# A change to a kernel

A Trainium2 kernel in Tile for eight cores. Each change is traced through the code before it is run; then its result is given, and at the end why.

## The inputs

From the reference program:

~~~python
kernel_name = 'mk_audio_tower_d1_tok_audfeat1024_r4_b118d9'
~~~

The reference program's inputs, by name, type and shape, before any split over the cores:

~~~text
x: bfloat16 [64, 80, 125]
L0_tok_W: bfloat16 [640, 256]
L0_tok_b: bfloat16 [256]
L0_tok_gamma: bfloat16 [256]
L0_tok_beta: bfloat16 [256]
L0_attn_w_q: bfloat16 [256, 256]
L0_attn_w_k: bfloat16 [256, 256]
L0_attn_w_v: bfloat16 [256, 256]
L0_attn_w_o: bfloat16 [256, 256]
L0_ffn_gate_w: bfloat16 [8, 256]
L0_ffn_gate_b: bfloat16 [8]
L0_ffn_w1: bfloat16 [8, 256, 1024]
L0_ffn_b1: bfloat16 [8, 1024]
L0_ffn_w2: bfloat16 [8, 1024, 256]
L0_ffn_b2: bfloat16 [8, 256]
~~~

## The kernel

This version passes the check below.

~~~python
import numpy as np
import concourse.bass as bass
from concourse import mybir
F32 = mybir.dt.float32
BF16 = mybir.dt.bfloat16
FP16 = mybir.dt.float16
ALU = mybir.AluOpType
ACT = mybir.ActivationFunctionType
AX = mybir.AxisListType
P = 128
D = 256
NE = 8
H = 1024
NB = 4
S = 30
EPS = 1e-5
RMAGIC = 1536.0
def input_shard_spec():
    return {"x": (("core_a", "core_b", "hbm"), None, None)}
def _consts():
    c = np.zeros((P, 128 + 128 + 8), np.float32)
    for p in range(P):
        for q in range(P):
            if p // 32 == q // 32 and p % 32 < S:
                c[p, q] = 1.0 / S
    c[:, 128:256] = np.eye(P)
    for p in range(P):
        c[p, 256] = 1.0 if (p // 16) % 2 == 0 else 0.0
        c[p, 257] = 1.0 if (p // 16) % 2 == 1 else 0.0
        c[p, 258 + p // 32] = 1.0 if p % 32 < S else 0.0
    return c
def kernel(tc, ins, outs):
    nc = tc.nc
    out = outs[0]
    V, A, G, T, SP = nc.vector, nc.scalar, nc.gpsimd, nc.tensor, nc.sync
    ctab = nc.inline_tensor(_consts(), "ctab")
    with (
        tc.sbuf_pool(name="cst", bufs=1) as cst,
        tc.sbuf_pool(name="wk", bufs=2) as wk,
        tc.sbuf_pool(name="sm", bufs=2) as sm,
        tc.sbuf_pool(name="hp", bufs=3) as hp,
        tc.psum_pool(name="ps", bufs=4) as ps,
    ):
        A.preload_act_table_set("natural_log_exp_and_others")
        xs = []
        for c in range(2):
            xt = cst.tile([80, NB + 1, 128], BF16, name=f"x{c}")
            V.memset(xt[:, 0:NB, 125:128], 0.0)
            V.memset(xt[:, NB, 0:8], 0.0)
            SP.dma_start(
                xt[:, 0:NB, 0:125],
                ins["x"][c * NB:(c + 1) * NB].rearrange("b m t -> m b t"),
            )
            xs.append(xt)
        wt = cst.tile([80, 8, D], BF16, name="wt")
        A.dma_start(wt[:], ins["L0_tok_W"].rearrange("(m f) d -> m f d", f=8))
        brow = cst.tile([1, D], BF16, name="brow")
        A.dma_start(brow[:], ins["L0_tok_b"][None, :])
        ct = cst.tile([P, 264], F32, name="ct")
        A.dma_start(ct[:], ctab[:, :])
        gam = cst.tile([P, D], BF16, name="gam")
        bet = cst.tile([P, D], BF16, name="bet")
        G.dma_start(gam[:], ins["L0_tok_gamma"][None, :].broadcast_to([P, D]))
        G.dma_start(bet[:], ins["L0_tok_beta"][None, :].broadcast_to([P, D]))
        wall = cst.tile([P, 4, 2, D], BF16, name="wall")
        for i, n in enumerate("qkvo"):
            SP.dma_start(wall[:, i], ins[f"L0_attn_w_{n}"].rearrange("(o p) i -> p o i", p=P))
        gw = cst.tile([NE, D], BF16, name="gw")
        G.dma_start(gw[:], ins["L0_ffn_gate_w"][:, :])
        gb = cst.tile([1, NE], BF16, name="gb")
        G.dma_start(gb[:], ins["L0_ffn_gate_b"][None, :])
        b1r = cst.tile([64, P], BF16, name="b1r")
        G.dma_start(b1r[:], ins["L0_ffn_b1"].rearrange("e (m p) -> (e m) p", p=P))
        b2r = cst.tile([NE, D], BF16, name="b2r")
        G.dma_start(b2r[:], ins["L0_ffn_b2"][:, :])
        w1s, w2s = [], []
        for e in range(NE):
            w1t = cst.tile([P, 2, H], BF16, name=f"w1_{e}")
            SP.dma_start(w1t[:], ins["L0_ffn_w1"][e].rearrange("(k p) h -> p k h", p=P))
            w2t = cst.tile([P, 8, D], BF16, name=f"w2_{e}")
            SP.dma_start(w2t[:], ins["L0_ffn_w2"][e].rearrange("(m p) o -> p m o", p=P))
            w1s.append(w1t)
            w2s.append(w2t)
        ones = cst.tile([1, P], BF16, name="ones")
        V.memset(ones[:], 1.0)
        onesf = cst.tile([P, P], F32, name="onesf")
        V.memset(onesf[:], 1.0)
        epst = cst.tile([P, 1], F32, name="epst")
        V.memset(epst[:], EPS)
        blk = ct[:, 0:128]
        idf = ct[:, 128:256]
        idb = cst.tile([P, P], BF16, name="idb")
        V.tensor_copy(idb[:], idf)
        asum = cst.tile([P, 4], F32, name="asum")
        for i in range(4):
            if i < 2:
                V.tensor_reduce(asum[:, i:i + 1], wall[:, i], AX.XY, ALU.add, apply_absolute_value=True)
            else:
                junk = wk.tile([P, 2, D], BF16, name="junk")
                A.activation(junk[:], wall[:, i], ACT.Abs, accum_out=asum[:, i:i + 1])
        psm = ps.tile([P, 4], F32, tag="mm", name="psm")
        T.matmul(psm[:], onesf[:], asum[:], start=True, stop=True)
        wm = cst.tile([P, 4], F32, name="wm")
        V.tensor_scalar(wm[:], psm[:], 1.0 / (D * D), 1e-5, ALU.mult, ALU.max)
        thr = cst.tile([P, 4], F32, name="thr")
        V.tensor_scalar(thr[:], wm[:], 0.5, None, ALU.mult)
        nthr = cst.tile([P, 4], F32, name="nthr")
        V.tensor_scalar(nthr[:], wm[:], -0.5, None, ALU.mult)
        qks = cst.tile([P, 1], F32, name="qks")
        V.tensor_scalar(qks[:], wm[:, 0:1], wm[:, 1:2], 0.25, ALU.mult, ALU.mult)
        wT = []
        for i in range(4):
            neg = wk.tile([P, 2 * D], BF16, name="neg")
            V.tensor_scalar(neg[:], wall[:, i].rearrange("p a b -> p (a b)"), nthr[:, i:i + 1], None, ALU.is_lt)
            ter = wk.tile([P, 2, D], BF16, name="ter")
            V.scalar_tensor_tensor(ter[:].rearrange("p a b -> p (a b)"), wall[:, i].rearrange("p a b -> p (a b)"),
                                   thr[:, i:i + 1], neg[:], ALU.is_gt, ALU.subtract)
            pt = ps.tile([P, 2, D], BF16, tag="mm", name="pt")
            for k in range(2):
                for o in range(2):
                    T.transpose(pt[:, k, o * P:(o + 1) * P], ter[:, o, k * P:(k + 1) * P], idb[:])
            wtt = cst.tile([P, 2, D], BF16, name=f"wT{i}")
            A.copy(wtt[:], pt[:])
            wT.append(wtt)
        gwT = cst.tile([P, 2, NE], BF16, name="gwT")
        pg = ps.tile([P, 2, NE], BF16, tag="mm", name="pg")
        for k in range(2):
            T.transpose(pg[:, k], gw[:, k * P:(k + 1) * P], idb[:NE, :NE])
        A.copy(gwT[:], pg[:])
        b1T = cst.tile([P, 64], F32, name="b1T")
        pb = ps.tile([P, 64], BF16, tag="mm", name="pb")
        T.transpose(pb[:], b1r[:], idb[:64, :64])
        A.copy(b1T[:], pb[:])
        def rsq(dst, src, scale=-0.5):
            ln = sm.tile([P, 1], F32, name="ln")
            A.activation(ln[:], src, ACT.Ln, bias=epst[:])
            A.activation(dst, ln[:], ACT.Exp, scale=scale)
        def quantize(cen, rb, cmax, c):
            am = sm.tile([P, 1], F32, name="am")
            V.tensor_scalar(am[:], cmax, rb, 1e-5, ALU.mult, ALU.max)
            rc = sm.tile([P, 1], F32, name="rc")
            V.reciprocal(rc[:], am[:])
            qs = sm.tile([P, 1], F32, name="qs")
            V.tensor_scalar(qs[:], rc[:], rb, 127.0, ALU.mult, ALU.mult)
            dq = sm.tile([P, 1], F32, name="dq")
            V.tensor_scalar(dq[:], am[:], 1.0 / 127.0, None, ALU.mult)
            qi = wk.tile([P, D], FP16, name="qi")
            V.tensor_scalar(qi[:], cen, qs[:], RMAGIC, ALU.mult, ALU.add)
            y = wk.tile([P, D], BF16, name="y")
            V.tensor_scalar(y[:], qi[:], RMAGIC, dq[:], ALU.subtract, ALU.mult)
            return y
        hs, KT2, QT, vms = [], [], [], []
        for c in range(2):
            p0 = ps.tile([P, D], F32, tag="mm", name="p0")
            T.matmul(p0[:], ones[:], brow[:], start=True, stop=False)
            for f in range(8):
                lh = xs[c][:].rearrange("m b t -> m (b t)")[:, f:f + 512:4]
                T.matmul(p0[:], lh, wt[:, f], start=False, stop=(f == 7))
            st = sm.tile([P, 6], F32, name="st")
            V.bn_stats(st[:], p0[:])
            mv = sm.tile([P, 2], F32, name="mv")
            V.bn_aggr(mv[:], st[:])
            r0 = sm.tile([P, 1], F32, name="r0")
            rsq(r0[:], mv[:, 1:2])
            t0 = wk.tile([P, D], F32, name="t0")
            V.scalar_tensor_tensor(t0[:], p0[:], mv[:, 0:1], gam[:], ALU.subtract, ALU.mult)
            h = cst.tile([P, D], F32, name=f"h{c}")
            V.scalar_tensor_tensor(h[:], t0[:], r0[:], bet[:], ALU.mult, ALU.add)
            hs.append(h)
            st2 = sm.tile([P, 6], F32, name="st2")
            V.bn_stats(st2[:], h[:])
            mv2 = sm.tile([P, 2], F32, name="mv2")
            V.bn_aggr(mv2[:], st2[:])
            r2 = sm.tile([P, 1], F32, name="r2")
            rsq(r2[:], mv2[:, 1:2])
            cen = wk.tile([P, D], F32, name="cen")
            V.tensor_scalar(cen[:], h[:], mv2[:, 0:1], None, ALU.subtract)
            cmax = sm.tile([P, 1], F32, name="cmax")
            V.tensor_reduce(cmax[:], cen[:], AX.X, ALU.max, apply_absolute_value=True)
            rat = sm.tile([P, 1], F32, name="rat")
            V.tensor_scalar(rat[:], mv2[:, 1:2], r2[:], r2[:], ALU.mult, ALU.mult)
            pv = ps.tile([P, 1], F32, tag="mm", name="pv")
            T.matmul(pv[:], blk, rat[:], start=True, stop=True)
            rb = sm.tile([P, 1], F32, name="rb")
            rsq(rb[:], pv[:])
            s1 = sm.tile([P, 1], F32, name="s1")
            V.tensor_scalar(s1[:], rb[:], r2[:], None, ALU.mult)
            y = quantize(cen[:], s1[:], cmax[:], c)
            pt = ps.tile([P, 2, P], BF16, tag="mm", name="pt2")
            for k in range(2):
                T.transpose(pt[:, k], y[:, k * P:(k + 1) * P], idb[:])
            yT = wk.tile([P, 2, P], BF16, name="yT")
            A.copy(yT[:], pt[:])
            pk = ps.tile([P, 2, P], F32, tag="mm", name="pk")
            pq = ps.tile([P, 2, P], F32, tag="mm", name="pq")
            for pp, w in ((pk, 1), (pq, 0)):
                for j in range(2):
                    for k in range(2):
                        T.matmul(pp[:, j], wT[w][:, k, j * P:(j + 1) * P], yT[:, k], start=(k == 0), stop=(k == 1))
            kt = wk.tile([P, 2, 2, P], BF16, name="kt")
            V.tensor_scalar(kt[:, 0], pk[:], ct[:, 256:257], None, ALU.mult)
            A.activation(kt[:, 1], pk[:], ACT.Copy, scale=ct[:, 257:258])
            qt = wk.tile([P, 2, P], BF16, name="qt")
            A.copy(qt[:], pq[:])
            KT2.append(kt)
            QT.append(qt)
            pvv = ps.tile([P, D], F32, tag="mm", name="pvv")
            for k in range(2):
                T.matmul(pvv[:], yT[:, k], wT[2][:, k], start=(k == 0), stop=(k == 1))
            vm = wk.tile([P, NB, 16, 17], BF16, name="vm")
            vb = wk.tile([P, 16, 17], BF16, name="vb")
            G.memset(vb[:, :, 16:17], 1.0)
            A.copy(vb[:, :, 0:16], pvv[:].rearrange("p (h d) -> p h d", h=16))
            for b in range(NB):
                G.tensor_scalar(vm[:, b], vb[:], ct[:, 258 + b:259 + b], None, ALU.mult)
            vms.append(vm)
        xnT = cst.tile([P, 2, 2, P], BF16, name="xnT")
        accs, gates = [], []
        with tc.psum_pool(name="psc", bufs=1) as psc:
            sc_ps = []
            for c in range(2):
                sc = psc.tile([P, 4, 512], F32, name="sc")
                for g in range(4):
                    for b in range(NB):
                        for j in range(2):
                            T.matmul(
                                sc[32 * b:32 * b + 32, g, j * 64:j * 64 + 60].rearrange("p (i k) -> p i k", i=2),
                                QT[c][32 * g:32 * g + 32, j, 32 * b:32 * b + 32],
                                KT2[c][32 * g:32 * g + 32, :, j, 32 * b:32 * b + S],
                                start=True, stop=True, tile_position=(32 * g, 32 * b),
                            )
                sv = sc[:, :, 0:128].rearrange("p g (j x) -> p g j x", j=2)[:, :, :, 0:60].rearrange(
                    "p g j (i k) -> p g j i k", i=2)
                mx = wk.tile([P, 4, 2, 2], F32, name="mx")
                sub = wk.tile([P, 4, 2, 2, 32], BF16, name="sub")
                if c == 0 or c == 1:
                    G.memset(sub[:], 0.0)
                for j in range(2):
                    V.tensor_reduce(mx[:, :, j], sv[:, :, j], AX.X, ALU.max)
                    V.tensor_tensor(sub[:, :, j, :, 0:S], sv[:, :, j],
                                    mx[:, :, j].unsqueeze(3).broadcast_to([P, 4, 2, S]), ALU.subtract)
                pe = wk.tile([P, 16, 32], BF16, name="pe")
                A.activation(pe[:], sub[:].rearrange("p g j i k -> p (g j i) k"), ACT.Exp, scale=qks[:])
                pT = wk.tile([P, 16, 32], BF16, name="pT")
                V.transpose(pT[:].rearrange("p h k -> p (h k)"), pe[:].rearrange("p h k -> p (h k)"))
                po = ps.tile([P, 16, 17], F32, tag="mm", name="po")
                for g in range(4):
                    for j in range(2):
                        for i in range(2):
                            hh = j * 8 + g * 2 + i
                            sl = g * 4 + j * 2 + i
                            for b in range(NB):
                                T.matmul(po[32 * b:32 * b + 32, hh], pT[:, sl], vms[c][:, b, hh],
                                         start=True, stop=True, tile_position=(0, 32 * b))
                ri = sm.tile([P, 16], F32, name="ri")
                V.reciprocal(ri[:], po[:, :, 16])
                rim = sm.tile([P, 16], F32, name="rim")
                V.tensor_scalar(rim[:], ri[:], wm[:, 2:3], None, ALU.mult)
                o = wk.tile([P, D], F32, name="o")
                V.tensor_tensor(o[:].rearrange("p (h d) -> p h d", h=16), po[:, :, 0:16],
                                rim[:].unsqueeze(2).broadcast_to([P, 16, 16]), ALU.mult)
                st = sm.tile([P, 6], F32, name="sto")
                V.bn_stats(st[:], o[:])
                mv = sm.tile([P, 2], F32, name="mvo")
                V.bn_aggr(mv[:], st[:])
                me = sm.tile([P, 2], F32, name="me")
                V.tensor_copy(me[:, 0:1], mv[:, 0:1])
                V.tensor_scalar(me[:, 1:2], mv[:, 0:1], mv[:, 0:1], mv[:, 1:2], ALU.mult, ALU.add)
                pv = ps.tile([P, 2], F32, tag="mm", name="pvo")
                T.matmul(pv[:], blk, me[:], start=True, stop=True)
                mb = sm.tile([P, 2], F32, name="mb")
                V.tensor_copy(mb[:], pv[:])
                vb_ = sm.tile([P, 1], F32, name="vb_")
                nm2 = sm.tile([P, 1], F32, name="nm2")
                V.tensor_scalar(nm2[:], mb[:, 0:1], mb[:, 0:1], None, ALU.mult)
                V.tensor_scalar(vb_[:], mb[:, 1:2], nm2[:], 0.0, ALU.subtract, ALU.max)
                rb = sm.tile([P, 1], F32, name="rbo")
                rsq(rb[:], vb_[:])
                cen = wk.tile([P, D], F32, name="ceno")
                V.tensor_scalar(cen[:], o[:], mb[:, 0:1], None, ALU.subtract)
                cmax = sm.tile([P, 1], F32, name="cmaxo")
                V.tensor_reduce(cmax[:], cen[:], AX.X, ALU.max, apply_absolute_value=True)
                y = quantize(cen[:], rb[:], cmax[:], c)
                pt = ps.tile([P, 2, P], BF16, tag="mm", name="pt3")
                for k in range(2):
                    T.transpose(pt[:, k], y[:, k * P:(k + 1) * P], idb[:])
                yT = wk.tile([P, 2, P], BF16, name="yTo")
                A.copy(yT[:], pt[:])
                pw = ps.tile([P, D], F32, tag="mm", name="pw")
                for k in range(2):
                    T.matmul(pw[:], yT[:, k], wT[3][:, k], start=(k == 0), stop=(k == 1))
                h2 = cst.tile([P, D], F32, name=f"hh{c}")
                V.scalar_tensor_tensor(h2[:], pw[:], wm[:, 3:4], hs[c][:], ALU.mult, ALU.add)
                st = sm.tile([P, 6], F32, name="st3")
                V.bn_stats(st[:], h2[:])
                mv = sm.tile([P, 2], F32, name="mv3")
                V.bn_aggr(mv[:], st[:])
                r3 = sm.tile([P, 1], F32, name="r3")
                rsq(r3[:], mv[:, 1:2])
                xn = wk.tile([P, D], BF16, name="xn")
                V.tensor_scalar(xn[:], h2[:], mv[:, 0:1], r3[:], ALU.subtract, ALU.mult)
                pt = ps.tile([P, 2, P], BF16, tag="mm", name="pt4")
                for k in range(2):
                    T.transpose(pt[:, k], xn[:, k * P:(k + 1) * P], idb[:])
                A.copy(xnT[:, :, c], pt[:])
                pl = ps.tile([P, NE], F32, tag="mm", name="pl")
                T.matmul(pl[:], ones[:], gb[:], start=True, stop=False)
                for k in range(2):
                    T.matmul(pl[:], xnT[:, k, c], gwT[:, k], start=False, stop=(k == 1))
                m8 = sm.tile([P, 8], F32, name="m8")
                V.max(m8[:], pl[:])
                nm = sm.tile([P, 1], F32, name="nm")
                V.tensor_scalar(nm[:], m8[:, 0:1], -1.0, None, ALU.mult)
                ex = sm.tile([P, NE], F32, name="ex")
                es = sm.tile([P, 1], F32, name="es")
                A.activation(ex[:], pl[:], ACT.Exp, bias=nm[:], accum_out=es[:])
                er = sm.tile([P, 1], F32, name="er")
                V.reciprocal(er[:], es[:])
                mk = sm.tile([P, NE], F32, name="mk")
                V.tensor_scalar(mk[:], pl[:], m8[:, 1:2], er[:], ALU.is_ge, ALU.mult)
                gt = cst.tile([P, NE], F32, name=f"gt{c}")
                V.tensor_tensor(gt[:], mk[:], ex[:], ALU.mult)
                gates.append(gt)
                pgt = ps.tile([NE, P], F32, tag="mm", name="pgt")
                T.transpose(pgt[:], gt[:], idf)
                gT = wk.tile([NE, P], BF16, name="gT")
                A.copy(gT[:], pgt[:])
                pb2 = ps.tile([P, D], F32, tag="mm", name="pb2")
                T.matmul(pb2[:], gT[:], b2r[:], start=True, stop=True)
                ac = cst.tile([P, D], F32, name=f"acc{c}")
                V.tensor_tensor(ac[:], pb2[:], h2[:], ALU.add)
                accs.append(ac)
        mine = cst.tile([P, 2, D], BF16, name="mine")
        hbufs = []
        for i in range(3):
            hb = cst.tile([P, 8, 8, 32], BF16, name=f"hb{i}")
            G.memset(hb[:].rearrange("p a b c -> p (a b) c")[:, :, S:32], 0.0)
            hbufs.append(hb)
        xv = xnT[:].rearrange("p k c (b t) -> p k (c b) t", t=32)[:, :, :, 0:S]
        with tc.psum_pool(name="psh", bufs=4, reuse_waits="tile") as psh:
            for e in range(NE):
                hb = hbufs[e % 3]
                for m2 in range(4):
                    ph = psh.tile([P, 2, 240], F32, name="ph")
                    for mm in range(2):
                        m = m2 * 2 + mm
                        for k in range(2):
                            T.matmul(ph[:, mm].rearrange("p (b t) -> p b t", t=S),
                                     w1s[e][:, k, m * P:(m + 1) * P], xv[:, k], start=(k == 0), stop=(k == 1))
                    for mm in range(2):
                        m = m2 * 2 + mm
                        dst = hb[:, m, :, 0:S]
                        src = ph[:, mm].rearrange("p (b t) -> p b t", t=S)
                        bia = b1T[:, e * 8 + m:e * 8 + m + 1]
                        if mm == 0:
                            A.activation(dst, src, ACT.Relu, bias=bia)
                        else:
                            V.tensor_scalar(dst, src, bia, 0.0, ALU.add, ALU.max)
                for c in range(2):
                    py = ps.tile([P, D], F32, tag="mm", name="py")
                    for m in range(8):
                        T.matmul(py[:], hb[:, m, 4 * c:4 * c + 4].rearrange("p b t -> p (b t)"),
                                 w2s[e][:, m], start=(m == 0), stop=(m == 7))
                    dst = accs[c][:] if e < NE - 1 else mine[:, c]
                    V.scalar_tensor_tensor(dst, py[:], gates[c][:, e:e + 1], accs[c][:], ALU.mult, ALU.add)
        every = cst.tile([P, 8, 2 * D], BF16, name="every")
        with tc.collective(replica_groups=[list(range(8))], shared_outs=[every[:]], sems=1) as cc:
            (recv,) = cc.sems
            inc = cc.remote_dma_broadcast_einops(every[:], mine[:].rearrange("p c d -> p (c d)"),
                                                 remote_sem=recv, repeat="R p f -> S p R f")
            cc.wait_inc(recv, inc, acquire=[every[:]])
        ov = out.rearrange("(r c b) q d -> b q r c d", r=8, c=2)
        for b in range(NB):
            eng = SP if b % 2 == 0 else A
            eng.dma_start(ov[b], every[32 * b:32 * b + S].rearrange("q r (c d) -> q r c d", c=2))
~~~

## The check

Each version is built for the chip and then run in the instruction-level simulator with its race detector on. The run must end, and the outputs must be finite and agree with the reference within bounds. A version can fail by a data race, a semaphore race, a deadlock, NaN or inf, wrong values, a read of memory that it has not written, or a refusal by the build. The simulator fills memory that was never written with NaN and refuses most reads of bytes that still belong to an earlier tile. Tile gives a tile its slot at its first write; tiles of one tag take their slots in the order in which the code first writes them, while other ready work may be reordered; a deadlock over slots is found when the kernel is built.

## Change 1, to the kernel above

~~~diff
--- before.py
+++ after.py
@@ -15,14 +15,16 @@
 S = 30
 EPS = 1e-5
 RMAGIC = 1536.0
+NCT = 392
 def input_shard_spec():
     return {"x": (("core_a", "core_b", "hbm"), None, None)}
 def _consts():
-    c = np.zeros((P, 128 + 128 + 8), np.float32)
+    c = np.zeros((P, NCT), np.float32)
     for p in range(P):
         for q in range(P):
             if p // 32 == q // 32 and p % 32 < S:
                 c[p, q] = 1.0 / S
+                c[p, 264 + q] = 1.0
     c[:, 128:256] = np.eye(P)
     for p in range(P):
         c[p, 256] = 1.0 if (p // 16) % 2 == 0 else 0.0
@@ -37,299 +39,321 @@
     with (
         tc.sbuf_pool(name="cst", bufs=1) as cst,
         tc.sbuf_pool(name="wk", bufs=2) as wk,
-        tc.sbuf_pool(name="sm", bufs=2) as sm,
+        tc.sbuf_pool(name="sm", bufs=10) as sm,
         tc.sbuf_pool(name="hp", bufs=3) as hp,
-        tc.psum_pool(name="ps", bufs=4) as ps,
+        tc.psum_pool(name="ps", bufs=1) as ps,
     ):
         A.preload_act_table_set("natural_log_exp_and_others")
-        xs = []
+        xs = [cst.tile([80, NB + 1, 128], BF16, name=f"x{c}") for c in range(2)]
         for c in range(2):
-            xt = cst.tile([80, NB + 1, 128], BF16, name=f"x{c}")
-            V.memset(xt[:, 0:NB, 125:128], 0.0)
-            V.memset(xt[:, NB, 0:8], 0.0)
-            SP.dma_start(
-                xt[:, 0:NB, 0:125],
-                ins["x"][c * NB:(c + 1) * NB].rearrange("b m t -> m b t"),
-            )
-            xs.append(xt)
-        wt = cst.tile([80, 8, D], BF16, name="wt")
-        A.dma_start(wt[:], ins["L0_tok_W"].rearrange("(m f) d -> m f d", f=8))
-        brow = cst.tile([1, D], BF16, name="brow")
-        A.dma_start(brow[:], ins["L0_tok_b"][None, :])
-        ct = cst.tile([P, 264], F32, name="ct")
-        A.dma_start(ct[:], ctab[:, :])
-        gam = cst.tile([P, D], BF16, name="gam")
-        bet = cst.tile([P, D], BF16, name="bet")
-        G.dma_start(gam[:], ins["L0_tok_gamma"][None, :].broadcast_to([P, D]))
-        G.dma_start(bet[:], ins["L0_tok_beta"][None, :].broadcast_to([P, D]))
-        wall = cst.tile([P, 4, 2, D], BF16, name="wall")
-        for i, n in enumerate("qkvo"):
-            SP.dma_start(wall[:, i], ins[f"L0_attn_w_{n}"].rearrange("(o p) i -> p o i", p=P))
-        gw = cst.tile([NE, D], BF16, name="gw")
-        G.dma_start(gw[:], ins["L0_ffn_gate_w"][:, :])
-        gb = cst.tile([1, NE], BF16, name="gb")
-        G.dma_start(gb[:], ins["L0_ffn_gate_b"][None, :])
-        b1r = cst.tile([64, P], BF16, name="b1r")
-        G.dma_start(b1r[:], ins["L0_ffn_b1"].rearrange("e (m p) -> (e m) p", p=P))
-        b2r = cst.tile([NE, D], BF16, name="b2r")
-        G.dma_start(b2r[:], ins["L0_ffn_b2"][:, :])
-        w1s, w2s = [], []
-        for e in range(NE):
-            w1t = cst.tile([P, 2, H], BF16, name=f"w1_{e}")
-            SP.dma_start(w1t[:], ins["L0_ffn_w1"][e].rearrange("(k p) h -> p k h", p=P))
-            w2t = cst.tile([P, 8, D], BF16, name=f"w2_{e}")
-            SP.dma_start(w2t[:], ins["L0_ffn_w2"][e].rearrange("(m p) o -> p m o", p=P))
-            w1s.append(w1t)
-            w2s.append(w2t)
+            V.memset(xs[c][:, 0:NB, 125:128], 0.0)
+            V.memset(xs[c][:, NB, 0:8], 0.0)
         ones = cst.tile([1, P], BF16, name="ones")
         V.memset(ones[:], 1.0)
         onesf = cst.tile([P, P], F32, name="onesf")
         V.memset(onesf[:], 1.0)
         epst = cst.tile([P, 1], F32, name="epst")
         V.memset(epst[:], EPS)
+        wt = cst.tile([80, 8, D], BF16, name="wt")
+        brow = cst.tile([1, D], BF16, name="brow")
+        ct = cst.tile([P, NCT], F32, name="ct")
+        gam = cst.tile([P, D], BF16, name="gam")
+        bet = cst.tile([P, D], BF16, name="bet")
+        wall = cst.tile([P, 4, 2, D], BF16, name="wall")
+        gw = cst.tile([NE, D], BF16, name="gw")
+        gb = cst.tile([1, NE], BF16, name="gb")
+        b1r = cst.tile([64, P], BF16, name="b1r")
+        b2r = cst.tile([NE, D], BF16, name="b2r")
+        w1s = [cst.tile([P, 2, H], BF16, name=f"w1_{e}") for e in range(NE)]
+        w2s = [cst.tile([P, 8, D], BF16, name=f"w2_{e}") for e in range(NE)]
+        with tc.manual_schedule(engines={mybir.EngineType.SP, mybir.EngineType.Activation, mybir.EngineType.Pool}):
+            for c in range(2):
+                SP.dma_start(xs[c][:, 0:NB, 0:125], ins["x"][c * NB:(c + 1) * NB].rearrange("b m t -> m b t"))
+            A.dma_start(wt[:], ins["L0_tok_W"].rearrange("(m f) d -> m f d", f=8))
+            A.dma_start(brow[:], ins["L0_tok_b"][None, :])
+            A.dma_start(ct[:], ctab[:, :])
+            G.dma_start(gam[:], ins["L0_tok_gamma"][None, :].broadcast_to([P, D]))
+            G.dma_start(bet[:], ins["L0_tok_beta"][None, :].broadcast_to([P, D]))
+            for i, n in enumerate("qkvo"):
+                SP.dma_start(wall[:, i], ins[f"L0_attn_w_{n}"].rearrange("(o p) i -> p o i", p=P))
+            G.dma_start(gw[:], ins["L0_ffn_gate_w"][:, :])
+            G.dma_start(gb[:], ins["L0_ffn_gate_b"][None, :])
+            G.dma_start(b1r[:], ins["L0_ffn_b1"].rearrange("e (m p) -> (e m) p", p=P))
+            G.dma_start(b2r[:], ins["L0_ffn_b2"][:, :])
+            for e in range(NE):
+                SP.dma_start(w1s[e][:], ins["L0_ffn_w1"][e].rearrange("(k p) h -> p k h", p=P))
+                SP.dma_start(w2s[e][:], ins["L0_ffn_w2"][e].rearrange("(m p) o -> p m o", p=P))
+        idf = ct[:, 128:256]
         blk = ct[:, 0:128]
-        idf = ct[:, 128:256]
         idb = cst.tile([P, P], BF16, name="idb")
-        V.tensor_copy(idb[:], idf)
+        blh = cst.tile([P, P], FP16, name="blh")
         asum = cst.tile([P, 4], F32, name="asum")
-        for i in range(4):
-            if i < 2:
-                V.tensor_reduce(asum[:, i:i + 1], wall[:, i], AX.XY, ALU.add, apply_absolute_value=True)
-            else:
+        wm = cst.tile([P, 4], F32, name="wm")
+        thr = cst.tile([P, 4], F32, name="thr")
+        nthr = cst.tile([P, 4], F32, name="nthr")
+        qks = cst.tile([P, 1], F32, name="qks")
+        wT = [cst.tile([P, 2, D], BF16, name=f"wT{i}") for i in range(4)]
+        gwT = cst.tile([P, 2, NE], BF16, name="gwT")
+        b1T = cst.tile([P, 64], F32, name="b1T")
+        def weights():
+            V.tensor_copy(idb[:], idf)
+            V.tensor_copy(blh[:], ct[:, 264:392])
+            for i in range(4):
                 junk = wk.tile([P, 2, D], BF16, name="junk")
                 A.activation(junk[:], wall[:, i], ACT.Abs, accum_out=asum[:, i:i + 1])
-        psm = ps.tile([P, 4], F32, tag="mm", name="psm")
-        T.matmul(psm[:], onesf[:], asum[:], start=True, stop=True)
-        wm = cst.tile([P, 4], F32, name="wm")
-        V.tensor_scalar(wm[:], psm[:], 1.0 / (D * D), 1e-5, ALU.mult, ALU.max)
-        thr = cst.tile([P, 4], F32, name="thr")
-        V.tensor_scalar(thr[:], wm[:], 0.5, None, ALU.mult)
-        nthr = cst.tile([P, 4], F32, name="nthr")
-        V.tensor_scalar(nthr[:], wm[:], -0.5, None, ALU.mult)
-        qks = cst.tile([P, 1], F32, name="qks")
-        V.tensor_scalar(qks[:], wm[:, 0:1], wm[:, 1:2], 0.25, ALU.mult, ALU.mult)
-        wT = []
-        for i in range(4):
-            neg = wk.tile([P, 2 * D], BF16, name="neg")
-            V.tensor_scalar(neg[:], wall[:, i].rearrange("p a b -> p (a b)"), nthr[:, i:i + 1], None, ALU.is_lt)
-            ter = wk.tile([P, 2, D], BF16, name="ter")
-            V.scalar_tensor_tensor(ter[:].rearrange("p a b -> p (a b)"), wall[:, i].rearrange("p a b -> p (a b)"),
-                                   thr[:, i:i + 1], neg[:], ALU.is_gt, ALU.subtract)
-            pt = ps.tile([P, 2, D], BF16, tag="mm", name="pt")
-            for k in range(2):
-                for o in range(2):
-                    T.transpose(pt[:, k, o * P:(o + 1) * P], ter[:, o, k * P:(k + 1) * P], idb[:])
-            wtt = cst.tile([P, 2, D], BF16, name=f"wT{i}")
-            A.copy(wtt[:], pt[:])
-            wT.append(wtt)
-        gwT = cst.tile([P, 2, NE], BF16, name="gwT")
-        pg = ps.tile([P, 2, NE], BF16, tag="mm", name="pg")
-        for k in range(2):
-            T.transpose(pg[:, k], gw[:, k * P:(k + 1) * P], idb[:NE, :NE])
-        A.copy(gwT[:], pg[:])
-        b1T = cst.tile([P, 64], F32, name="b1T")
-        pb = ps.tile([P, 64], BF16, tag="mm", name="pb")
-        T.transpose(pb[:], b1r[:], idb[:64, :64])
-        A.copy(b1T[:], pb[:])
-        def rsq(dst, src, scale=-0.5):
-            ln = sm.tile([P, 1], F32, name="ln")
-            A.activation(ln[:], src, ACT.Ln, bias=epst[:])
-            A.activation(dst, ln[:], ACT.Exp, scale=scale)
-        def quantize(cen, rb, cmax, c):
-            am = sm.tile([P, 1], F32, name="am")
-            V.tensor_scalar(am[:], cmax, rb, 1e-5, ALU.mult, ALU.max)
-            rc = sm.tile([P, 1], F32, name="rc")
-            V.reciprocal(rc[:], am[:])
-            qs = sm.tile([P, 1], F32, name="qs")
-            V.tensor_scalar(qs[:], rc[:], rb, 127.0, ALU.mult, ALU.mult)
-            dq = sm.tile([P, 1], F32, name="dq")
-            V.tensor_scalar(dq[:], am[:], 1.0 / 127.0, None, ALU.mult)
+            yield
+            psm = ps.tile([P, 4], F32, tag="mm2", name="psm")
+            T.matmul(psm[:], onesf[:], asum[:], start=True, stop=True)
+            V.tensor_scalar(wm[:], psm[:], 1.0 / (D * D), 1e-5, ALU.mult, ALU.max)
+            V.tensor_scalar(thr[:], wm[:], 0.5, None, ALU.mult)
+            V.tensor_scalar(nthr[:], wm[:], -0.5, None, ALU.mult)
+            V.tensor_scalar(qks[:], wm[:, 0:1], wm[:, 1:2], 0.25, ALU.mult, ALU.mult)
+            yield
+            for i in (1, 0, 2, 3):
+                wv = wall[:, i].rearrange("p a b -> p (a b)")
+                neg = wk.tile([P, 2 * D], BF16, name="neg")
+                V.tensor_scalar(neg[:], wv, nthr[:, i:i + 1], None, ALU.is_lt)
+                yield
+                ter = wk.tile([P, 2, D], BF16, name="ter")
+                V.scalar_tensor_tensor(ter[:].rearrange("p a b -> p (a b)"), wv,
+                                       thr[:, i:i + 1], neg[:], ALU.is_gt, ALU.subtract)
+                pt = ps.tile([P, 2, D], BF16, tag="mm2", name="pt")
+                for k in range(2):
+                    for o in range(2):
+                        T.transpose(pt[:, k, o * P:(o + 1) * P], ter[:, o, k * P:(k + 1) * P], idb[:])
+                A.copy(wT[i][:], pt[:])
+                yield
+            pg = ps.tile([P, 2, NE], BF16, tag="mm2", name="pg")
+            for k in range(2):
+                T.transpose(pg[:, k], gw[:, k * P:(k + 1) * P], idb[:NE, :NE])
+            A.copy(gwT[:], pg[:])
+            pb = ps.tile([P, 64], BF16, tag="mm2", name="pb")
+            T.transpose(pb[:], b1r[:], idb[:64, :64])
+            A.copy(b1T[:], pb[:])
+        xnT = cst.tile([P, 2, 2, P], BF16, name="xnT")
+        accs = [None, None]
+        gates = [None, None]
+        LQ = float(np.log(1e-5 / 127.0))
+        lqt = cst.tile([P, 1], F32, name="lqt")
+        V.memset(lqt[:], LQ)
+        def small(n=1, dt=F32):
+            return sm.tile([P, n], dt, name=f"s{n}", tag=f"s{n}{dt}")
+        def stats(src):
+            st = small(6)
+            V.bn_stats(st[:], src)
+            mv = small(2)
+            V.bn_aggr(mv[:], st[:])
+            return mv
+        def lnv(src, scale=1.0):
+            l = small()
+            A.activation(l[:], src, ACT.Ln, bias=epst[:], scale=scale)
+            return l
+        def expv(l, scale, bias=0.0):
+            r = small()
+            A.activation(r[:], l, ACT.Exp, scale=scale, bias=bias)
+            return r
+        def quant(c, cen, cm, fl, s1):
+            m = small()
+            V.tensor_scalar(m[:], cm, fl, None, ALU.max)
+            qs = small()
+            V.reciprocal(qs[:], m[:])
+            dq = small()
+            V.tensor_scalar(dq[:], m[:], s1, None, ALU.mult)
             qi = wk.tile([P, D], FP16, name="qi")
             V.tensor_scalar(qi[:], cen, qs[:], RMAGIC, ALU.mult, ALU.add)
             y = wk.tile([P, D], BF16, name="y")
             V.tensor_scalar(y[:], qi[:], RMAGIC, dq[:], ALU.subtract, ALU.mult)
             return y
-        hs, KT2, QT, vms = [], [], [], []
-        for c in range(2):
-            p0 = ps.tile([P, D], F32, tag="mm", name="p0")
+        def tpose(c, y, dst):
+            pt = ps.tile([P, 2, P], BF16, tag=f"mm{c}", name="ptp")
+            for k in range(2):
+                T.transpose(pt[:, k], y[:, k * P:(k + 1) * P], idb[:])
+            A.copy(dst, pt[:])
+        def chunk(c):
+            mm = f"mm{c}"
+            p0 = ps.tile([P, D], F32, tag=mm, name="p0")
             T.matmul(p0[:], ones[:], brow[:], start=True, stop=False)
             for f in range(8):
                 lh = xs[c][:].rearrange("m b t -> m (b t)")[:, f:f + 512:4]
                 T.matmul(p0[:], lh, wt[:, f], start=False, stop=(f == 7))
-            st = sm.tile([P, 6], F32, name="st")
-            V.bn_stats(st[:], p0[:])
-            mv = sm.tile([P, 2], F32, name="mv")
-            V.bn_aggr(mv[:], st[:])
-            r0 = sm.tile([P, 1], F32, name="r0")
-            rsq(r0[:], mv[:, 1:2])
+            yield
+            mv = stats(p0[:])
             t0 = wk.tile([P, D], F32, name="t0")
             V.scalar_tensor_tensor(t0[:], p0[:], mv[:, 0:1], gam[:], ALU.subtract, ALU.mult)
+            r0 = expv(lnv(mv[:, 1:2])[:], -0.5)
+            yield
             h = cst.tile([P, D], F32, name=f"h{c}")
             V.scalar_tensor_tensor(h[:], t0[:], r0[:], bet[:], ALU.mult, ALU.add)
-            hs.append(h)
-            st2 = sm.tile([P, 6], F32, name="st2")
-            V.bn_stats(st2[:], h[:])
-            mv2 = sm.tile([P, 2], F32, name="mv2")
-            V.bn_aggr(mv2[:], st2[:])
-            r2 = sm.tile([P, 1], F32, name="r2")
-            rsq(r2[:], mv2[:, 1:2])
+            yield
+            mv2 = stats(h[:])
+            l1 = lnv(mv2[:, 1:2])
+            rr = expv(l1[:], -1.0)
             cen = wk.tile([P, D], F32, name="cen")
             V.tensor_scalar(cen[:], h[:], mv2[:, 0:1], None, ALU.subtract)
-            cmax = sm.tile([P, 1], F32, name="cmax")
+            rat = small(1, FP16)
+            V.tensor_scalar(rat[:], mv2[:, 1:2], rr[:], None, ALU.mult)
+            yield
+            pv = ps.tile([P, 1], F32, tag=mm, name="pv")
+            T.matmul(pv[:], blh[:], rat[:], start=True, stop=True)
+            cmax = small()
             V.tensor_reduce(cmax[:], cen[:], AX.X, ALU.max, apply_absolute_value=True)
-            rat = sm.tile([P, 1], F32, name="rat")
-            V.tensor_scalar(rat[:], mv2[:, 1:2], r2[:], r2[:], ALU.mult, ALU.mult)
-            pv = ps.tile([P, 1], F32, tag="mm", name="pv")
-            T.matmul(pv[:], blk, rat[:], start=True, stop=True)
-            rb = sm.tile([P, 1], F32, name="rb")
-            rsq(rb[:], pv[:])
-            s1 = sm.tile([P, 1], F32, name="s1")
-            V.tensor_scalar(s1[:], rb[:], r2[:], None, ALU.mult)
-            y = quantize(cen[:], s1[:], cmax[:], c)
-            pt = ps.tile([P, 2, P], BF16, tag="mm", name="pt2")
-            for k in range(2):
-                T.transpose(pt[:, k], y[:, k * P:(k + 1) * P], idb[:])
+            cm = small()
+            V.tensor_scalar(cm[:], cmax[:], 1.0 / 127.0, None, ALU.mult)
+            hb_ = small()
+            V.tensor_scalar(hb_[:], l1[:], 0.5, LQ, ALU.mult, ALU.add)
+            hn_ = small()
+            V.tensor_scalar(hn_[:], l1[:], -0.5, None, ALU.mult)
+            l2 = lnv(pv[:], 1.0 / S)
+            fl = expv(l2[:], 0.5, hb_[:])
+            s1 = expv(l2[:], -0.5, hn_[:])
+            yield
+            y = quant(c, cen[:], cm[:], fl[:], s1[:])
+            yield
             yT = wk.tile([P, 2, P], BF16, name="yT")
-            A.copy(yT[:], pt[:])
-            pk = ps.tile([P, 2, P], F32, tag="mm", name="pk")
-            pq = ps.tile([P, 2, P], F32, tag="mm", name="pq")
+            tpose(c, y, yT[:])
+            yield
+            pkq = ps.tile([P, 2, 2, P], F32, tag=mm, name="pkq")
+            pk, pq = pkq[:, 0], pkq[:, 1]
             for pp, w in ((pk, 1), (pq, 0)):
                 for j in range(2):
                     for k in range(2):
                         T.matmul(pp[:, j], wT[w][:, k, j * P:(j + 1) * P], yT[:, k], start=(k == 0), stop=(k == 1))
             kt = wk.tile([P, 2, 2, P], BF16, name="kt")
-            V.tensor_scalar(kt[:, 0], pk[:], ct[:, 256:257], None, ALU.mult)
-            A.activation(kt[:, 1], pk[:], ACT.Copy, scale=ct[:, 257:258])
+            V.tensor_scalar(kt[:, 0], pk, ct[:, 256:257], None, ALU.mult)
             qt = wk.tile([P, 2, P], BF16, name="qt")
-            A.copy(qt[:], pq[:])
-            KT2.append(kt)
-            QT.append(qt)
-            pvv = ps.tile([P, D], F32, tag="mm", name="pvv")
+            A.copy(qt[:], pq)
+            A.activation(kt[:, 1], pk, ACT.Copy, scale=ct[:, 257:258])
+            pvv = ps.tile([P, D], F32, tag="mm2", name="pvv")
             for k in range(2):
                 T.matmul(pvv[:], yT[:, k], wT[2][:, k], start=(k == 0), stop=(k == 1))
+            yield
             vm = wk.tile([P, NB, 16, 17], BF16, name="vm")
             vb = wk.tile([P, 16, 17], BF16, name="vb")
             G.memset(vb[:, :, 16:17], 1.0)
             A.copy(vb[:, :, 0:16], pvv[:].rearrange("p (h d) -> p h d", h=16))
             for b in range(NB):
-                G.tensor_scalar(vm[:, b], vb[:], ct[:, 258 + b:259 + b], None, ALU.mult)
-            vms.append(vm)
-        xnT = cst.tile([P, 2, 2, P], BF16, name="xnT")
-        accs, gates = [], []
+                G.tensor_scalar(vm[:, b], vb[:], ct[:, 258 + b:259 + b], 0.0, ALU.mult, ALU.add)
+            sc = psc.tile([P, 4, 512], F32, name="sc")
+            for b in range(NB):
+                for j in range(2):
+                    for g in range(4):
+                        T.matmul(
+                            sc[32 * b:32 * b + 32, g, j * 60:j * 60 + 60].rearrange("p (i k) -> p i k", i=2),
+                            qt[32 * g:32 * g + 32, j, 32 * b:32 * b + 32],
+                            kt[32 * g:32 * g + 32, :, j, 32 * b:32 * b + S],
+                            start=True, stop=True, tile_position=(32 * g, 32 * b),
+                        )
+            yield
+            sv = sc[:, :, 0:120].rearrange("p g (x k) -> p g x k", k=S)
+            mx = wk.tile([P, 4, 4], F32, name="mx")
+            V.tensor_reduce(mx[:], sv, AX.X, ALU.max)
+            sub = subs[c]
+            V.tensor_tensor(sub[:, :, :, 0:S], sv, mx[:].unsqueeze(3).broadcast_to([P, 4, 4, S]), ALU.subtract)
+            pe = wk.tile([P, 16 * 32], BF16, name="pe")
+            A.activation(pe[:], sub[:].rearrange("p g x k -> p (g x k)"), ACT.Exp, scale=qks[:])
+            yield
+            pT = wk.tile([P, 16, 32], BF16, name="pT")
+            V.transpose(pT[:].rearrange("p h k -> p (h k)"), pe[:])
+            po = ps.tile([P, 16, 17], F32, tag=mm, name="po")
+            for sl in range(16):
+                g, j, i = sl // 4, (sl // 2) % 2, sl % 2
+                hh = j * 8 + g * 2 + i
+                for b in range(NB):
+                    T.matmul(po[32 * b:32 * b + 32, hh], pT[:, sl], vm[:, b, hh],
+                             start=True, stop=True, tile_position=(0, 32 * b))
+            yield
+            ri = small(16)
+            V.reciprocal(ri[:], po[:, :, 16])
+            rim = small(16)
+            V.tensor_scalar(rim[:], ri[:], wm[:, 2:3], None, ALU.mult)
+            o = wk.tile([P, D], F32, name="o")
+            V.tensor_tensor(o[:].rearrange("p (h d) -> p h d", h=16), po[:, :, 0:16],
+                            rim[:].unsqueeze(2).broadcast_to([P, 16, 16]), ALU.mult)
+            yield
+            mv = stats(o[:])
+            me = small(2)
+            V.tensor_copy(me[:, 0:1], mv[:, 0:1])
+            V.tensor_scalar(me[:, 1:2], mv[:, 0:1], mv[:, 0:1], mv[:, 1:2], ALU.mult, ALU.add)
+            pv = ps.tile([P, 2], F32, tag=mm, name="pvo")
+            T.matmul(pv[:], blk, me[:], start=True, stop=True)
+            yield
+            mb = small(2)
+            V.tensor_copy(mb[:], pv[:])
+            cen = wk.tile([P, D], F32, name="ceno")
+            V.tensor_scalar(cen[:], o[:], mb[:, 0:1], None, ALU.subtract)
+            nm2 = small()
+            V.tensor_scalar(nm2[:], mb[:, 0:1], mb[:, 0:1], None, ALU.mult)
+            vbt = small()
+            V.tensor_scalar(vbt[:], mb[:, 1:2], nm2[:], 0.0, ALU.subtract, ALU.max)
+            l2 = lnv(vbt[:])
+            fl = expv(l2[:], 0.5, lqt[:])
+            s1 = expv(l2[:], -0.5)
+            cmax = small()
+            V.tensor_reduce(cmax[:], cen[:], AX.X, ALU.max, apply_absolute_value=True)
+            cm = small()
+            V.tensor_scalar(cm[:], cmax[:], 1.0 / 127.0, None, ALU.mult)
+            yield
+            y = quant(c, cen[:], cm[:], fl[:], s1[:])
+            yield
+            yT = wk.tile([P, 2, P], BF16, name="yTo")
+            tpose(c, y, yT[:])
+            yield
+            pw = ps.tile([P, D], F32, tag=mm, name="pw")
+            for k in range(2):
+                T.matmul(pw[:], yT[:, k], wT[3][:, k], start=(k == 0), stop=(k == 1))
+            h2 = cst.tile([P, D], F32, name=f"hh{c}")
+            V.scalar_tensor_tensor(h2[:], pw[:], wm[:, 3:4], h[:], ALU.mult, ALU.add)
+            yield
+            mv = stats(h2[:])
+            r3 = expv(lnv(mv[:, 1:2])[:], -0.5)
+            yield
+            xn = wk.tile([P, D], BF16, name="xn")
+            V.tensor_scalar(xn[:], h2[:], mv[:, 0:1], r3[:], ALU.subtract, ALU.mult)
+            yield
+            tpose(c, xn, xnT[:, :, c])
+            pl = ps.tile([P, NE], F32, tag=mm, name="pl")
+            T.matmul(pl[:], ones[:], gb[:], start=True, stop=False)
+            for k in range(2):
+                T.matmul(pl[:], xnT[:, k, c], gwT[:, k], start=False, stop=(k == 1))
+            yield
+            m8 = small(8)
+            V.max(m8[:], pl[:])
+            nm = small()
+            V.tensor_scalar(nm[:], m8[:, 0:1], -1.0, None, ALU.mult)
+            ex = small(NE)
+            es = small()
+            A.activation(ex[:], pl[:], ACT.Exp, bias=nm[:], accum_out=es[:])
+            er = small()
+            V.reciprocal(er[:], es[:])
+            mk = small(NE)
+            V.tensor_scalar(mk[:], pl[:], m8[:, 1:2], er[:], ALU.is_ge, ALU.mult)
+            gt = cst.tile([P, NE], F32, name=f"gt{c}")
+            V.tensor_tensor(gt[:], mk[:], ex[:], ALU.mult)
+            gates[c] = gt
+            yield
+            pgt = ps.tile([NE, P], F32, tag=mm, name="pgt")
+            T.transpose(pgt[:], gt[:], idf)
+            gT = wk.tile([NE, P], BF16, name="gT")
+            A.copy(gT[:], pgt[:])
+            pb2 = ps.tile([P, D], F32, tag="mm2", name="pb2")
+            T.matmul(pb2[:], gT[:], b2r[:], start=True, stop=True)
+            ac = cst.tile([P, D], F32, name=f"acc{c}")
+            V.tensor_tensor(ac[:], pb2[:], h2[:], ALU.add)
+            accs[c] = ac
+        subs = []
+        for c in range(2):
+            sb = cst.tile([P, 4, 4, 32], FP16, name=f"sub{c}")
+            G.memset(sb[:, :, :, S:32], 0.0)
+            subs.append(sb)
         with tc.psum_pool(name="psc", bufs=1) as psc:
-            sc_ps = []
-            for c in range(2):
-                sc = psc.tile([P, 4, 512], F32, name="sc")
-                for g in range(4):
-                    for b in range(NB):
-                        for j in range(2):
-                            T.matmul(
-                                sc[32 * b:32 * b + 32, g, j * 64:j * 64 + 60].rearrange("p (i k) -> p i k", i=2),
-                                QT[c][32 * g:32 * g + 32, j, 32 * b:32 * b + 32],
-                                KT2[c][32 * g:32 * g + 32, :, j, 32 * b:32 * b + S],
-                                start=True, stop=True, tile_position=(32 * g, 32 * b),
-                            )
-                sv = sc[:, :, 0:128].rearrange("p g (j x) -> p g j x", j=2)[:, :, :, 0:60].rearrange(
-                    "p g j (i k) -> p g j i k", i=2)
-                mx = wk.tile([P, 4, 2, 2], F32, name="mx")
-                sub = wk.tile([P, 4, 2, 2, 32], BF16, name="sub")
-                if c == 0 or c == 1:
-                    G.memset(sub[:], 0.0)
-                for j in range(2):
-                    V.tensor_reduce(mx[:, :, j], sv[:, :, j], AX.X, ALU.max)
-                    V.tensor_tensor(sub[:, :, j, :, 0:S], sv[:, :, j],
-                                    mx[:, :, j].unsqueeze(3).broadcast_to([P, 4, 2, S]), ALU.subtract)
-                pe = wk.tile([P, 16, 32], BF16, name="pe")
-                A.activation(pe[:], sub[:].rearrange("p g j i k -> p (g j i) k"), ACT.Exp, scale=qks[:])
-                pT = wk.tile([P, 16, 32], BF16, name="pT")
-                V.transpose(pT[:].rearrange("p h k -> p (h k)"), pe[:].rearrange("p h k -> p (h k)"))
-                po = ps.tile([P, 16, 17], F32, tag="mm", name="po")
-                for g in range(4):
-                    for j in range(2):
-                        for i in range(2):
-                            hh = j * 8 + g * 2 + i
-                            sl = g * 4 + j * 2 + i
-                            for b in range(NB):
-                                T.matmul(po[32 * b:32 * b + 32, hh], pT[:, sl], vms[c][:, b, hh],
-                                         start=True, stop=True, tile_position=(0, 32 * b))
-                ri = sm.tile([P, 16], F32, name="ri")
-                V.reciprocal(ri[:], po[:, :, 16])
-                rim = sm.tile([P, 16], F32, name="rim")
-                V.tensor_scalar(rim[:], ri[:], wm[:, 2:3], None, ALU.mult)
-                o = wk.tile([P, D], F32, name="o")
-                V.tensor_tensor(o[:].rearrange("p (h d) -> p h d", h=16), po[:, :, 0:16],
-                                rim[:].unsqueeze(2).broadcast_to([P, 16, 16]), ALU.mult)
-                st = sm.tile([P, 6], F32, name="sto")
-                V.bn_stats(st[:], o[:])
-                mv = sm.tile([P, 2], F32, name="mvo")
-                V.bn_aggr(mv[:], st[:])
-                me = sm.tile([P, 2], F32, name="me")
-                V.tensor_copy(me[:, 0:1], mv[:, 0:1])
-                V.tensor_scalar(me[:, 1:2], mv[:, 0:1], mv[:, 0:1], mv[:, 1:2], ALU.mult, ALU.add)
-                pv = ps.tile([P, 2], F32, tag="mm", name="pvo")
-                T.matmul(pv[:], blk, me[:], start=True, stop=True)
-                mb = sm.tile([P, 2], F32, name="mb")
-                V.tensor_copy(mb[:], pv[:])
-                vb_ = sm.tile([P, 1], F32, name="vb_")
-                nm2 = sm.tile([P, 1], F32, name="nm2")
-                V.tensor_scalar(nm2[:], mb[:, 0:1], mb[:, 0:1], None, ALU.mult)
-                V.tensor_scalar(vb_[:], mb[:, 1:2], nm2[:], 0.0, ALU.subtract, ALU.max)
-                rb = sm.tile([P, 1], F32, name="rbo")
-                rsq(rb[:], vb_[:])
-                cen = wk.tile([P, D], F32, name="ceno")
-                V.tensor_scalar(cen[:], o[:], mb[:, 0:1], None, ALU.subtract)
-                cmax = sm.tile([P, 1], F32, name="cmaxo")
-                V.tensor_reduce(cmax[:], cen[:], AX.X, ALU.max, apply_absolute_value=True)
-                y = quantize(cen[:], rb[:], cmax[:], c)
-                pt = ps.tile([P, 2, P], BF16, tag="mm", name="pt3")
-                for k in range(2):
-                    T.transpose(pt[:, k], y[:, k * P:(k + 1) * P], idb[:])
-                yT = wk.tile([P, 2, P], BF16, name="yTo")
-                A.copy(yT[:], pt[:])
-                pw = ps.tile([P, D], F32, tag="mm", name="pw")
-                for k in range(2):
-                    T.matmul(pw[:], yT[:, k], wT[3][:, k], start=(k == 0), stop=(k == 1))
-                h2 = cst.tile([P, D], F32, name=f"hh{c}")
-                V.scalar_tensor_tensor(h2[:], pw[:], wm[:, 3:4], hs[c][:], ALU.mult, ALU.add)
-                st = sm.tile([P, 6], F32, name="st3")
-                V.bn_stats(st[:], h2[:])
-                mv = sm.tile([P, 2], F32, name="mv3")
-                V.bn_aggr(mv[:], st[:])
-                r3 = sm.tile([P, 1], F32, name="r3")
-                rsq(r3[:], mv[:, 1:2])
-                xn = wk.tile([P, D], BF16, name="xn")
-                V.tensor_scalar(xn[:], h2[:], mv[:, 0:1], r3[:], ALU.subtract, ALU.mult)
-                pt = ps.tile([P, 2, P], BF16, tag="mm", name="pt4")
-                for k in range(2):
-                    T.transpose(pt[:, k], xn[:, k * P:(k + 1) * P], idb[:])
-                A.copy(xnT[:, :, c], pt[:])
-                pl = ps.tile([P, NE], F32, tag="mm", name="pl")
-                T.matmul(pl[:], ones[:], gb[:], start=True, stop=False)
-                for k in range(2):
-                    T.matmul(pl[:], xnT[:, k, c], gwT[:, k], start=False, stop=(k == 1))
-                m8 = sm.tile([P, 8], F32, name="m8")
-                V.max(m8[:], pl[:])
-                nm = sm.tile([P, 1], F32, name="nm")
-                V.tensor_scalar(nm[:], m8[:, 0:1], -1.0, None, ALU.mult)
-                ex = sm.tile([P, NE], F32, name="ex")
-                es = sm.tile([P, 1], F32, name="es")
-                A.activation(ex[:], pl[:], ACT.Exp, bias=nm[:], accum_out=es[:])
-                er = sm.tile([P, 1], F32, name="er")
-                V.reciprocal(er[:], es[:])
-                mk = sm.tile([P, NE], F32, name="mk")
-                V.tensor_scalar(mk[:], pl[:], m8[:, 1:2], er[:], ALU.is_ge, ALU.mult)
-                gt = cst.tile([P, NE], F32, name=f"gt{c}")
-                V.tensor_tensor(gt[:], mk[:], ex[:], ALU.mult)
-                gates.append(gt)
-                pgt = ps.tile([NE, P], F32, tag="mm", name="pgt")
-                T.transpose(pgt[:], gt[:], idf)
-                gT = wk.tile([NE, P], BF16, name="gT")
-                A.copy(gT[:], pgt[:])
-                pb2 = ps.tile([P, D], F32, tag="mm", name="pb2")
-                T.matmul(pb2[:], gT[:], b2r[:], start=True, stop=True)
-                ac = cst.tile([P, D], F32, name=f"acc{c}")
-                V.tensor_tensor(ac[:], pb2[:], h2[:], ALU.add)
-                accs.append(ac)
+            wg = weights()
+            gens = [wg, wg, chunk(0), chunk(1)]
+            while gens:
+                for g_ in list(gens):
+                    try:
+                        next(g_)
+                    except StopIteration:
+                        gens = [z for z in gens if z is not g_]
         mine = cst.tile([P, 2, D], BF16, name="mine")
         hbufs = []
         for i in range(3):
@@ -357,7 +381,7 @@
                         else:
                             V.tensor_scalar(dst, src, bia, 0.0, ALU.add, ALU.max)
                 for c in range(2):
-                    py = ps.tile([P, D], F32, tag="mm", name="py")
+                    py = ps.tile([P, D], F32, tag=f"mm{c}", name="py")
                     for m in range(8):
                         T.matmul(py[:], hb[:, m, 4 * c:4 * c + 4].rearrange("p b t -> p (b t)"),
                                  w2s[e][:, m], start=(m == 0), stop=(m == 7))
~~~

### Trace

1. The hunks in order.
 - `NCT = 392`; `_consts` gains a 0/1 block matrix in columns 264..391.
 - Pools: `sm` 2 to 10 bufs; `ps` 4 to 1 buf, now with tags `mm0`, `mm1`, `mm2`.
 - Tiles are created first; the load DMAs sit in `tc.manual_schedule` over SP, Activation and Pool.
 - Weight preparation becomes the generator `weights()`; all four absolute sums run on ScalarE.
 - `rsq`/`quantize` become `lnv`/`expv`/`quant` in log form; `small()` tags by width and dtype.
 - Both chunk loops become the generator `chunk(c)`: `pkq` shares one bank, `rat` and `blh` are FP16, the `sc` stride is 60, `sub` is FP16 in `cst`, and `po` is indexed by `sl`.
 - A round-robin driver runs `[wg, wg, chunk(0), chunk(1)]`; `py` uses `mm{c}`.

2. Constants. `c[p, 264 + q] = 1.0` lies under `p // 32 == q // 32 and p % 32 < S`; q ≤ 127 gives column 391 of 392. `ct` is `[P, NCT]`, loaded whole. The masks 256..261 are untouched. `blh` copies `ct[:, 264:392]`, 128 columns. Closed.

3. PSUM budget. `ps`: three tags of one bank. `sc` is 4·512·4 = 8192 bytes, four banks: 7 of 8. After `psc` closes, `psh` takes four: again 7. `pkq` is 2·2·128·4 = 2048 bytes, exactly one bank. The weight `pt` is 1024 bytes. It fits.

4. Driver order. `wg` advances twice per round. Its segments: W1 sums, W2 `psm`, W3/W4 for i=1, W5/W6 for i=0, W7/W8 for i=2, W9/W10 for i=3, W11 `pg`/`pb`. Round 1 runs W1 and W2, then chunk segment 1. Round 5 ends with `wT[3]`; round 6 does W11 and stops, and the second `next(wg)` raises StopIteration, caught. Chunk segment 8 (`pkq`, `pvv`) first reads `wT`, in round 8. `idb` is written in round 1 and read by the chunks in round 7. `wm`, `qks`, `gwT` all precede their readers. `psc` is bound before the first `next`. Every name has a prior writer.

5. Slots of `mm0`/`mm1`. Per chunk: p0, pv, ptp, pkq, po, pvo, ptp, pw, ptp, pl, pgt, then py. Does any tile keep a reader that needs a later tile of its tag? p0 is read by `stats` and `t0` before pv; pv by `lnv`; pkq by kt and qt; po by `ri` and `o`; pl by `max`, Exp and `mk` before `pgt`. Each is a chain where the reader precedes. No cycle.

6. Slots of `mm2` and `psc`. In round 8 chunk 0 writes `pvv`, then chunk 1 writes its own, while chunk 0's `A.copy(vb...)` comes in round 9. That copy needs only pvv0 and a `vb` slot (two bufs), so it does not depend on pvv1. Likewise sc0's readers in round 10 need only sc0, `mx` and `subs[0]`, though sc1's first write is coded earlier. `pb2` follows the same shape. No cycle.

7. Slots of `sm`, width 1 F32, ten bufs. Numbering first writes:
 - Round 2: l, r0 for c0 (1,2), then c1 (3,4).
 - Round 4: l1, rr for c0 (5,6), c1 (7,8).
 - Round 5 c0: cmax 9, cm 10, hb_ 11, hn_ 12, l2 13, fl 14, s1 15.
 - Round 5 c1: 16 to 22 in the same order.
 - Round 6: m, qs, dq are 23..25 and 26..28.

 Number 17 comes ten after 7, chunk 1's `l1`, and `l1` is still read by `hb_` (18) and `hn_` (19). Would 17 wait for 7 for ever? In a strict ring it would. Tile's scheduler allocates from a free pool, so the count of live tiles decides. Before 17, tiles that cannot yet be released are 7, 10 (read by 23), 14 (by 23), 15 (by 25) and 16 (by 17): five. Before 21: 10, 14, 15, 17, 18, 19, 20: seven. Before 22: seven again, since 18 ends with 21. The peak is eight of ten. Round 6 falls below that. The later statistics segment leaves fl, s1, cm per chunk, six, plus brief ones. This closes with a free pool, and would not with a ring.

8. Other `sm` tags: width 8 has m8, ex, mk per chunk, six in all; width 16 four; widths 2 and 6 have consumers nearby; the FP16 tag two. In `wk`, `y` and `qi` have four instances each, and each is consumed in its own chunk before the next. `junk` is never read. Closed.

9. Log algebra. Old: am = max(cmax·s1, 1e-5), qs = 127·s1/am, dq = am/127. New: m = max(cmax/127, 1e-5/(127·s1)); 1/m = 127·s1/am and m·s1 = am/127. `fl` = exp(0.5·l2 + 0.5·l1 + LQ) is 1e-5/(127·s1); `s1` = exp(−0.5·l2 − 0.5·l1). `rr` = exp(−l1) is the old r2². In the output path `lqt` supplies LQ alone. Equal. `l2` scales the 0/1 sum by 1/30 inside Ln, matching the old `blk` product. FP16 in `rat` (at most about 1) costs about 2^-11 relative and reaches `dq` only, unless the floor binds.

10. NaN? Ln always has `epst` added to a nonnegative value. A row with zero `cen` gives 0·qs, with qs finite since `fl` is about 1e-10 or more.

11. `sc`. Offsets j·60 cover 0..119; `sv` reads 0:120 as x = j·2+i, matching sl = 4g+2j+i in `po`. All 128 partitions are written by b. The inner g loop places different row tiles into different banks g, so the Trainium skill's warning on row tiles sharing a bank is not met. Each group has one matmul, so `start=True` clearing bits loses no sum.

12. `sub`. The G memset writes columns 30..31, V writes 0..29; ScalarE reads all 32, every byte written. Pad keys give exp(0)=1 and are removed by the `ct` mask in `vm`. FP16 holds the differences unless they exceed 65504 in size, far above what 16-term products of these normalised values give. Access patterns have three free dimensions.

13. `pkq`. V and ScalarE read one bank that PE also writes. A bank collision? It is one tile, and Tile serialises same-bank pairs of two engines within a tensor. Groups run one after another, so `start` of pq clears bits of finished sums only. Closed.

14. Operands. G's `tensor_scalar` reads SBUF only. FP16 `blh` and `rat` pair in a matmul into F32. Bias is a `[P,1]` tile or 0.0. DMAs within `manual_schedule` read only kernel inputs and `ctab`, and write disjoint bytes from the memsets; no wait inside depends on a later instruction. How that block orders its engines internally is not printed.

15. Weighing. No fault is certain. The riskiest access is the first write of chunk 1's `cm` in the ten-slot tag, closed by the free-pool count of at most eight live. Next is the shared `pkq` bank, closed by same-bank serialisation. The forecast is a pass, with a slot deadlock as the residual risk.

Verdict before the run: it passes the check (chance of passing: 77 in 100).

### Result

The version passed the check.

## Why change 1 passed

A near version read memory that it had not written, or went out of bounds:

~~~text
concourse.bass_interp.WorkerFailure: Worker process crashed during simulation: 1 (exit code 1), 2 (exit code 1), 3 (exit code 1), 4 (exit code 1), 5 (exit code 1), 6 (exit code 1), 7 (exit code 1), 8 (exit code 1)
Worker 1 raised RuntimeError: Attempt to read data for sbuf tensor wT2_191 (id: 46) accessed memory that's uninitialized
(The other workers' errors are in this exception's `raised`, and on stderr.)
~~~

From that version to this one:

~~~diff
--- before.py
+++ after.py
@@ -213,6 +213,6 @@
             tpose(c, y, yT[:])
             yield
-            pk = ps.tile([P, 2, P], F32, tag=mm, name="pk")
-            pq = ps.tile([P, 2, P], F32, tag=mm, name="pq")
+            pkq = ps.tile([P, 2, 2, P], F32, tag=mm, name="pkq")
+            pk, pq = pkq[:, 0], pkq[:, 1]
             for pp, w in ((pk, 1), (pq, 0)):
                 for j in range(2):
@@ -220,9 +220,9 @@
                         T.matmul(pp[:, j], wT[w][:, k, j * P:(j + 1) * P], yT[:, k], start=(k == 0), stop=(k == 1))
             kt = wk.tile([P, 2, 2, P], BF16, name="kt")
-            V.tensor_scalar(kt[:, 0], pk[:], ct[:, 256:257], None, ALU.mult)
+            V.tensor_scalar(kt[:, 0], pk, ct[:, 256:257], None, ALU.mult)
             qt = wk.tile([P, 2, P], BF16, name="qt")
-            A.copy(qt[:], pq[:])
-            A.activation(kt[:, 1], pk[:], ACT.Copy, scale=ct[:, 257:258])
-            pvv = ps.tile([P, D], F32, tag=mm, name="pvv")
+            A.copy(qt[:], pq)
+            A.activation(kt[:, 1], pk, ACT.Copy, scale=ct[:, 257:258])
+            pvv = ps.tile([P, D], F32, tag="mm2", name="pvv")
             for k in range(2):
                 T.matmul(pvv[:], yT[:, k], wT[2][:, k], start=(k == 0), stop=(k == 1))
@@ -336,5 +336,5 @@
             gT = wk.tile([NE, P], BF16, name="gT")
             A.copy(gT[:], pgt[:])
-            pb2 = ps.tile([P, D], F32, tag=mm, name="pb2")
+            pb2 = ps.tile([P, D], F32, tag="mm2", name="pb2")
             T.matmul(pb2[:], gT[:], b2r[:], start=True, stop=True)
             ac = cst.tile([P, D], F32, name=f"acc{c}")
@@ -347,5 +347,6 @@
             subs.append(sb)
         with tc.psum_pool(name="psc", bufs=1) as psc:
-            gens = [chunk(0), chunk(1), weights()]
+            wg = weights()
+            gens = [wg, wg, chunk(0), chunk(1)]
             while gens:
                 for g_ in list(gens):
@@ -353,5 +354,5 @@
                         next(g_)
                     except StopIteration:
-                        gens.remove(g_)
+                        gens = [z for z in gens if z is not g_]
         mine = cst.tile([P, 2, D], BF16, name="mine")
         hbufs = []
~~~

The easiest break is the order in which the generators emit code. Chunk segment 8 is the first to read `wT`: `wT[1]` and `wT[0]` for `pkq`, then `wT[2]` in `T.matmul(pvv[:], yT[:, k], wT[2][:, k], ...)`. `A.copy(wT[i][:], pt[:])` must be emitted before that read, because a dependency exists only on a write that is already in the code.

The near version ran `gens = [chunk(0), chunk(1), weights()]`, so `weights()` advanced once per round, after the chunks. With `for i in (1, 0, 2, 3)`, its segments 4, 6, 8 and 10 fill `wT[1]`, `wT[0]`, `wT[2]` and `wT[3]`. `chunk(0)` therefore read `wT[2]` in round 8 before `weights()` wrote it later in that same round. The message names exactly `wT2_191` as uninitialized; `wT[1]` and `wT[0]` had been written in rounds 4 and 6.

The passing version has `gens = [wg, wg, chunk(0), chunk(1)]`: two segments per round, ahead of the chunks. `wT[2]` is written in round 4 and `wT[3]` in round 5, well before round 8. The rule comes from the code order and the message.

On a chip. No chip run of this version is shown, and a pass in the simulator leaves that open.

The trace in hindsight. The forecast was right. Step 4 decided it: its round-by-round count puts every `wT` write ahead of segment 8. Step 15 ranked the ten-slot tag as riskiest; the near run failed on emission order, which step 4 had already closed.

Step 10 is false: "`fl` is about 1e-10 or more". In the first quantization, zero variance over a whole block gives (1e-5/127)·1e-5, about 7.9e-13; its reciprocal is still finite, so the conclusion stands. Two smaller slips are harmless. Step 1 says that `po` is indexed by `sl`; the loop and `pT` are, but the tile is indexed by `hh`. Step 6 says that `pb2` follows the same shape as `pvv` and `sc`; no `yield` parts its matmul from the add that reads it, so chunk 0's read is emitted before chunk 1's first write.

The pass settles step 7's doubt: the build found no slot deadlock, where a strict ring would have blocked number 17. Step 14 rests partly on the unprinted ordering inside `manual_schedule`.

To carry over. When straight-line code becomes round-robin generators, count segments per round for each shared tile and check that its write is emitted before its first read, including the order within the same round.
